# A change to a kernel

A Trainium2 kernel in raw Bass. Each change is traced through the code before it is run; then its result is given, and at the end why.

## The inputs

From the reference program:

~~~python
kernel_name = 'mk_gnn_preln_d1_gnn_r32_a49891'
_drawn_inputs = setup_inputs
def setup_inputs(seed: int=0):
    np.random.seed(seed)
    _w = jnp.asarray
    def _rec_inputs():
        import jax
        import jax.numpy as jnp
        _gk = jax.random.key(seed)
        x = -0.0006008 + 1.001 * jax.random.normal(jax.random.fold_in(_gk, 1), (3125, 256), jnp.float32)
        src = jax.random.randint(jax.random.fold_in(_gk, 2), (50000,), 0, 3125, jnp.int32)
        dst = jnp.minimum((3125 * jax.random.uniform(jax.random.fold_in(_gk, 3), (50000,)) ** 2.0).astype(jnp.int32), 99999)
        _o = jnp.argsort(dst, stable=True)
        src = src[_o]
        dst = dst[_o]
        return (x, src, dst)
    x, src, dst = _rec_inputs()
    def _L0_gnn_setup():
        import jax, jax.numpy as jnp
        import numpy as np
        N_NODES = 10000
        N_EDGES = 10000
        IN_CH = 256
        LATENT = 128
        OUT_CH = 256
        def _glorot(key, fan_in, fan_out):
            s = jnp.sqrt(2.0 / (fan_in + fan_out)).astype(jnp.float32)
            return jax.random.normal(key, (fan_in, fan_out), dtype=jnp.float32) * s
        def _sage_conv(x, src, dst, Wl, Wr, b):
            n = x.shape[0]
            agg = jax.ops.segment_sum(x[src], dst, num_segments=n)
            deg = jax.ops.segment_sum(jnp.ones_like(dst, dtype=x.dtype), dst, num_segments=n)
            mean = agg / jnp.maximum(deg, 1.0)[:, None]
            return mean @ Wl + x @ Wr + b
        key = jax.random.key(seed)
        ks = jax.random.split(key, 16)
        x = jax.random.normal(ks[0], (N_NODES, IN_CH), dtype=jnp.float32)
        edge_index = jax.random.randint(ks[1], (2, N_EDGES), 0, N_NODES, dtype=jnp.int64)
        dims = [(IN_CH, 2 * LATENT), (2 * LATENT, LATENT), (LATENT, 2 * LATENT), (2 * LATENT, OUT_CH)]
        params = {}
        for i, (fi, fo) in enumerate(dims, start=1):
            params[f'Wl{i}'] = _glorot(ks[2 + 3 * (i - 1)], fi, fo)
            params[f'Wr{i}'] = _glorot(ks[3 + 3 * (i - 1)], fi, fo)
            params[f'b{i}'] = jnp.zeros((fo,), dtype=jnp.float32)
        return {'x': x, 'edge_index': edge_index, **params}
    _L0_gnn_all = _L0_gnn_setup()
    _L0_gnn_in = {k: v for k, v in _L0_gnn_all.items() if k in ('Wl1', 'Wr1', 'b1', 'Wl2', 'Wr2', 'b2', 'Wl3', 'Wr3', 'b3', 'Wl4', 'Wr4', 'b4')}
    del _L0_gnn_all
    return {'x': x, 'src': src, 'dst': dst, 'L0_gnn_Wl1': _L0_gnn_in['Wl1'], 'L0_gnn_Wr1': _L0_gnn_in['Wr1'], 'L0_gnn_b1': _L0_gnn_in['b1'], 'L0_gnn_Wl2': _L0_gnn_in['Wl2'], 'L0_gnn_Wr2': _L0_gnn_in['Wr2'], 'L0_gnn_b2': _L0_gnn_in['b2'], 'L0_gnn_Wl3': _L0_gnn_in['Wl3'], 'L0_gnn_Wr3': _L0_gnn_in['Wr3'], 'L0_gnn_b3': _L0_gnn_in['b3'], 'L0_gnn_Wl4': _L0_gnn_in['Wl4'], 'L0_gnn_Wr4': _L0_gnn_in['Wr4'], 'L0_gnn_b4': _L0_gnn_in['b4']}
def setup_inputs(seed=0):
    import zlib
    import numpy as np
    out = dict(_drawn_inputs(seed))
    spreads = {'L0_gnn_b1': (0.0, 0.1),
     'L0_gnn_b2': (0.0, 0.1),
     'L0_gnn_b3': (0.0, 0.1),
     'L0_gnn_b4': (0.0, 0.1)}
    factors = {}
    for name, (base, spread) in spreads.items():
        noise = np.random.default_rng([zlib.crc32(name.encode()), seed]).standard_normal(out[name].shape)
        drawn = base * np.exp(spread * noise) if base else spread * noise
        out[name] = jnp.asarray(drawn.astype(out[name].dtype))
    for name, factor in factors.items():
        out[name] = (out[name] * factor).astype(out[name].dtype)
    return out
~~~

## The kernel

This version passes the check below. Parts that the changes do not touch are left out, as marked.

~~~python
import concourse.bass as bass
from concourse import mybir
from contextlib import ExitStack, contextmanager
class Order:
    def __init__(self, engine, semaphore):
        self.engine, self.semaphore, self.count, self.before = engine, semaphore, 0, 0
    def after(self, instruction):
        instruction.then_inc(self.semaphore, 1)
        self.count += 1
        self.engine.wait_ge(self.semaphore, self.before + self.count)
    @contextmanager
    def rounds(self, done_rounds, per_round, n_rounds):
        start = self.count
        self.before, self.count = done_rounds * per_round + start, 0
        yield
# ... lines 16 to 22 stand in the diff
    E = src.shape[0]
    F2 = Wl2.shape[1]
    NT = -(-N // P)
    TAIL = N - (NT - 1) * P
    TPC = 4
    CH = TPC * P
    NFULL = (NT - 1) // TPC
    NCH = NFULL + 1
    assert NFULL * TPC == NT - 1 and 0 < TAIL <= P
    ET = -(-E // P)
    EG = -(-ET // P)
    WIN = 8
    PAIRS = -(-N // (2 * WIN))
    NWIN = 2 * PAIRS
    WPC = CH // WIN
    WTAIL = NWIN - NFULL * WPC
    KEYS = WIN * NT
    NPAD = NWIN * WIN
    PAD_DST = NPAD - 1
    assert PAD_DST >= N
    WCOLS = 4
    WP = NWIN // WCOLS
    assert WP * WCOLS == NWIN and WP <= P
    RING = 6
    BATCH = 4
    STEPS = ([21, 11, 9, 8, 7, 6, 6, 6] + [5] * 8 + [4] * 8 + [3] * 104 + [2] * NWIN)[:NWIN]
    def pairs_of(c):
        return list(range(c * WPC // 2, min((c + 1) * WPC // 2, PAIRS)))
    def steps_of(pairs):
        return sum(STEPS[2 * w] + STEPS[2 * w + 1] for w in pairs)
    ORDER = [NFULL - 1, NFULL] + list(range(NFULL - 2, -1, -1))
    assert NCH % 2 == 1 and NCH >= 5
    DUE = {-1: ORDER[0:1], 0: ORDER[1:3], **{q: [ORDER[q + 1]] for q in range(2, NCH - 2)}}
    FILLS = {q: [w for c in DUE.get(q, []) for w in pairs_of(c)] for q in range(-1, NCH)}
    spread = pairs_of(ORDER[-1])
    even = sum(steps_of(FILLS[q] + spread * (q == 0)) for q in range(0, NCH)) / (NCH - 2)
    for q in [0] + list(range(2, NCH - 2)):
        more = []
        while steps_of(FILLS[q] + more + spread[-1:]) <= even:
            more.insert(0, spread.pop())
        FILLS[q] += more
    FILLS[NCH - 2] = spread
    DUE[NCH - 2] = [ORDER[-1]]
    FILL = [w for q in range(-1, NCH) for w in FILLS[q]]
# ... lines 67 to 72 stand in the diff
        at = HOT_AT[w // 2] + STEPS[w - 1] * (w % 2)
        if not RUNS or RUNS[-1][2] != STEPS[w] or RUNS[-1][0] + RUNS[-1][1] != w:
            RUNS.append([w, 0, STEPS[w], at])
        RUNS[-1][1] += 1
    TRAILING = 0.1
    def script(q):
        events, left, total = [], list(FILLS[q]), steps_of(FILLS[q])
        for k in range(NT):
            if q >= 0:
                events.append(("sum", k))
            while left and total - steps_of(left) < total * (1 - TRAILING) * (k + 1) / NT:
                events.append(("window", left.pop(0)))
            if k == NT - 1:
                events.append(("summed", k))
# ... lines 87 to 91 left out
    TCOLS = (ET + max(STEPS) + BATCH + 1) // 2 * 2
    H0_SCALE = 2048.0
    FP16_ROOM = 32768.0
    EPS = 1e-5
    FAR = 1024.0
    ctx = ExitStack()
    with ctx:
        def sb(name, shape, dt):
            return ctx.enter_context(nc.sbuf_tensor(name, shape, dt))
        def pb(name, shape, dt):
            return ctx.enter_context(nc.psum_tensor(name, shape, dt))
        def sem(name):
            return ctx.enter_context(nc.semaphore(name))
        counts = sb("counts", [P, NT, NPAD], f16)
# ... lines 106 to 120 stand in the diff
        b4rows = late[:, 2 * D + 2 * F2:2 * D + 2 * F2 + D]
        plan = sb("plan", [1, NWIN, 2], i32)
        heavy = sb("heavy", [1, NCH], i32)
        W14 = sb("W14", [P, 2, 2, D], f32)
        Wl2_sb = sb("Wl2_sb", [P, 2, F2], f32)
        aggT = sb("aggT", [P, 2, CH], f32)
        selfT = sb("selfT", [P, 2, CH], f32)
        newT = sb("newT", [P, 2, CH], f32)
        partsT = sb("partsT", [P, 2, CH], f16)
        newH = sb("newH", [P, TPC, 2, D], f16)
        rdeg = sb("rdeg", [P, CH], f32)
        ident16 = sb("ident16", [P, P], f16)
        ident32 = sb("ident32", [P, P], f32)
        ones16 = sb("ones16", [P, P], f16)
        bT = sb("bT", [P, 5], f32)
        scale = sb("scale", [P, 3], f32)
        unscale = sb("unscale", [P, 4], f32)
        stats = sb("stats", [P, TPC, 6], f32)
        moments = sb("moments", [P, TPC, 2], f32)
        rstd = sb("rstd", [P, NCH, TPC], f32)
# ... lines 141 to 148 stand in the diff
            def take(*shape):
                size = 1
                for n in shape:
                    size *= n
                r = next(r for r in room if r[1] + size <= r[2])
                at = counts[:, r[0], :].bitcast(f32)[:, r[1]:r[1] + size]
                r[1] += size
                if len(shape) == 2:
                    at = at.rearrange("p (a b) -> p a b", a=shape[0])
                if len(shape) == 3:
                    at = at.rearrange("p (a b c) -> p a b c", a=shape[0], b=shape[1])
                return at
            return take
        XROWS = NCH
        x_in = [region(0, ORDER[2] * CH, [c])(TPC, D) for c in range(NCH)]
        lasting = region(CH, ORDER[2] * CH, range(XROWS, XROWS + 8))
        scratch = taker([[k, (ORDER[2] * CH if k < XROWS + 8 else 0) // 2, NPAD // 2] for k in range(NT)])
        meets = scratch(WCOLS * EG * P // 2).bitcast(f16).rearrange("p (h t) -> p h t", h=WCOLS)
        meets_b = scratch(WCOLS * EG * P // 2).bitcast(f16).rearrange("p (h t) -> p h t", h=WCOLS)
        picked = scratch(WCOLS * EG * P // 2).bitcast(f16).rearrange("p (h t) -> p h t", h=WCOLS)
        step_number = scratch(NSTEPS)
        step_win_key = scratch(NSTEPS)
        step_tile = scratch(NSTEPS)
        chosen = [scratch(NSTEPS) for _ in range(EG)]
        src_rows = scratch(EG, P).bitcast(i32)
        dst_rows = scratch(EG, P).bitcast(i32)
        tile_rows = scratch(EG, P).bitcast(i32)
        within_rows = scratch(EG, P).bitcast(i32)
        dst_f = scratch(EG, P)
        tile_f = scratch(EG, P)
        within_f = scratch(EG, P)
        key_f = scratch(EG, P)
        tile_up = scratch(EG * P // 2).bitcast(f16)
        tile_down = scratch(EG * P // 2).bitcast(f16)
        span = scratch(2, EG)
        win_first = scratch(WCOLS)
        win_last = scratch(WCOLS)
        lo_far = scratch(WCOLS)
        lo = scratch(WCOLS)
        hi = scratch(WCOLS)
        tile_number = scratch(EG)
        W3s = [lasting(D) for _ in range(2)]
        Wr2s = lasting(2, F2)
        ones32 = lasting(P)
        bias_rows = [lasting(D) for _ in range(3)]
        planning = region(CH + 2 * D, ORDER[2] * CH, range(XROWS + 2, XROWS + 8))
        lo_row = planning(NWIN)
        more_tiles = planning(NWIN)
        rounds_i = more_tiles.bitcast(i32)
        rounds_f = planning(NWIN)
        heavy_up = planning(NWIN)
        steps_row = planning(NWIN)
        place_up = planning(NWIN)
        heavy_f = planning(NCH)
        wsq1 = [lasting(2, D) for _ in range(2)]
        wsq2 = [lasting(2, F2) for _ in range(2)]
        wsq3 = [lasting(D) for _ in range(2)]
        norm1 = [lasting(D) for _ in range(2)]
        norm2 = [lasting(F2) for _ in range(2)]
        norm3 = [lasting(D) for _ in range(2)]
        bound = lasting(D)
        bound_b = lasting(D)
        sq_row = lasting(D)
        rownorm = lasting(4)
        tops = lasting(3)
        window_ps = pb("window_ps", [P, 2, 512], f32)
        degree_ps = pb("degree_ps", [P, 512], f32)
        agg_ps = pb("agg_ps", [P, 2, 512], f32)
        lin_ps = pb("lin_ps", [P, 2, 512], f32)
        turn_ps = pb("turn_ps", [P, 2 * TPC, P], f16)
        rdeg_d = nc.dram_tensor("rdeg_d", [1, NCH * CH], f32, kind="Internal").ap()
        hT_d = [nc.dram_tensor(f"hT{i}_d", [P, 2, NCH * CH], f32, kind="Internal").ap() for i in range(4)]
        H_d = [None] + [nc.dram_tensor(f"H{i}_d", [P, NT, 2 * w], f16, kind="Internal").ap()
# ... lines 222 to 254 left out
        hot_made = sem("hot_made")
        hot_used = sem("hot_used")
# ... lines 257 to 280 left out
        turn_copied = [sem(f"turn_copied_{i}") for i in L]
        H_stored = [sem(f"H_stored_{i}") for i in L]
        narrow_done = sem("narrow_done")
        summed = sem("summed")
        H_loaded = [sem(f"H_loaded_{i}") for i in range(NCH)]
        x4_loaded = sem("x4_loaded")
        x4_biased = sem("x4_biased")
        out_made = sem("out_made")
        out_stored = sem("out_stored")
        AGG = [0, 2, 1, 1, 2]
        SELF = [0, 2, 2, 1, 2]
        NEW = [0, 2, 1, 2, 2]
        TURNS = [0, 1, 1, 2, 0]
# ... lines 294 to 300 stand in the diff
        LAST = (TAIL, 1)
        def newH_flat(width):
            return newH[:, :, :, :].rearrange("p t h f -> p (t h f)")[:, 0:TPC * width].rearrange(
                "p (t w) -> p t w", t=TPC)
        def chunk_at(q):
            return ORDER[q] if isinstance(q, int) else q * -1 + NFULL
        def size_of(c):
            return LAST if isinstance(c, int) and c == NFULL else FULL
        def both(q, full, last):
            return full * q - (full - last if not isinstance(q, int) or q > 1 else 0)
        def over_places(eng, do):
            do(1, 1)
            do(2, 0)
# ... lines 314 to 316 left out
        def chunk_cols(c, n):
            return bass.ds(c * CH, n)
# ... lines 319 to 323 left out
        def _(sp):
# ... lines 325 to 362 left out
            small(bT[:, 0:2], b1.rearrange("(k p) -> p k", p=P), True)
            small(bT[:, 2:3], b2.rearrange("(k p) -> p k", p=P), True)
            small(bT[:, 3:5], b3.rearrange("(k p) -> p k", p=P), True)
            for i, b in enumerate((b1, b2, b3)):
                small(bias_rows[i][:, 0:b.shape[0]],
                      b.rearrange("(o n) -> o n", o=1).broadcast_to([P, b.shape[0]]))
            assert nw == NW
            for c in range(NCH):
                store_h0T(c)
            for l in (1, 2, 3, 4):
# ... lines 373 to 378 left out
                def load_rdeg(q):
                    c = chunk_at(q)
                    n, t = size_of(c)
                    sp.dma_start(rdeg[:, 0:n], rdeg_d[0:1, chunk_cols(c, n)].broadcast_to([P, n])
# ... lines 383 to 394 left out
                def store_H(q):
# ... lines 396 to 398 left out
                    sp.dma_start(H_d[l][:, bass.ds(c * TPC, t), :], newH_flat(2 * F2 * TURNS[l])[:, 0:t, :]
                                 ).then_inc(H_stored[l], 16)
                def store_out(q):
# ... lines 402 to 404 left out
                    o = newT[:, :, :].rearrange("p a b -> p (a b)").rearrange("p (t f) -> p t f", t=TPC)
# ... lines 406 to 417 left out
                def after(q, last=False):
                    sp.wait_ge(lin_done[l], both(q + 1, LIN[l], 1 if l == 4 else LIN[l]))
                    if not last:
# ... lines 421 to 424 left out
                    if l < 4:
                        store_new(q)
                        if l == 1 and not last:
                            store_rdeg(q + 1)
                        store_H(q)
                    else:
                        store_out(q)
                        if not last:
# ... lines 433 to 440 left out
                if l == 2:
# ... lines 442 to 444 left out
                    sp.dma_start(b4rows, b4.rearrange("(o n) -> o n", o=1).broadcast_to([P, D])
# ... lines 446 to 456 left out
                if l < 4:
# ... lines 458 to 460 left out
                    for c in ORDER[:-1]:
                        a, b = c * TPC, c * TPC + size_of(c)[1]
                        sp.dma_start(H_to[:, a:b, :], H_d[l][:, a:b, :]).then_inc(H_loaded[c], 16)
                after(NCH - 1, last=True)
                if l < 4:
                    sp.wait_ge(H_stored[l], 16 * NCH)
                    a = ORDER[-1] * TPC
                    sp.dma_start(H_to[:, a:a + TPC, :], H_d[l][:, a:a + TPC, :]).then_inc(H_loaded[ORDER[-1]], 16)
            sp.wait_ge(out_stored, 16 * NCH)
        @block.gpsimd
        def _(pool):
            order = Order(pool, pool_order)
            nc.gpsimd.memset(src_rows[:, EG - 1, :], 0).then_inc(pads_set, 1)
            nc.gpsimd.memset(dst_rows[:, EG - 1, :], PAD_DST).then_inc(pads_set, 1)
            order.after(nc.gpsimd.memset(ident32[:, :], 0.0))
            nc.gpsimd.affine_select(out=ident32[:, :], in_=ident32[:, :], compare_op=ALU.not_equal,
                                    fill=1.0, base=0, pattern=[[-1, P]], channel_multiplier=1
                                    ).then_inc(consts_made, 1)
            made = 1
            assert made == CONSTS_TURN
            def numbers(ap, pattern, base=0, rows=0):
                nonlocal made
                made += 1
                nc.gpsimd.iota(ap, pattern=pattern, base=base, channel_multiplier=rows,
                               allow_small_or_imprecise_dtypes=True).then_inc(consts_made, 1)
            def fill(ap, value):
                nonlocal made
                made += 1
                nc.gpsimd.memset(ap, value).then_inc(consts_made, 1)
            fill(eps[:, :], EPS)
            numbers(win_first, [[WIN * WP, WCOLS]], rows=WIN)
            numbers(win_last, [[WIN * WP, WCOLS]], base=WIN - 1, rows=WIN)
            numbers(tile_up, [[1, EG * P]], base=1)
            numbers(tile_down, [[-1, EG * P]], base=int(FAR))
            numbers(tile_number, [[P, EG]], rows=1)
            assert made == CONSTS_RANGE
            for w, n, k, at in RUNS:
                cols = slice(at, at + n * k)
                numbers(step_number[:, cols], [[0, n], [1, k]])
                numbers(step_win_key[:, cols], [[-KEYS, n], [0, k]], base=-KEYS * w)
                numbers(steps_row[:, w:w + n], [[0, n]], base=k)
# ... lines 502 to 509 stand in the diff
            fill(ones16[:, :], 1.0)
            fill(ones32, 1.0)
            fill(unscale[:, 0:1], 1.0 / H0_SCALE)
            pool.wait_ge(consts_made, made)
            made += 1
            nc.gpsimd.tensor_copy(ident16[:, :], ident32[:, :]).then_inc(consts_made, 1)
            assert made == CONSTS, (made, CONSTS)
            pool.wait_ge(late_loaded, LATE)
            def bias_x(q):
                n, t = size_of(chunk_at(q))
                pool.wait_ge(x4_loaded, 16 * (q + 1))
                for i in range(t):
                    q = P if n == CH else n
# ... lines 523 to 528 left out
        def heavy_group(q):
            return (hots_after(q) // RING + 1) % 2
        def heavy_windows(eng, c, regs, do):
# ... lines 532 to 534 left out
            with eng.If(n_heavy > 0):
                with eng.Fori(0, n_heavy) as i:
                    w = (c * WPC + i).with_bounds(min_val=0, max_val=NWIN - 1)
                    eng.load(regs[1:3], plan[0:1, bass.ds(w, 1), :])
                    do(w, eng.snap(regs[1], min_val=0, max_val=ET + max(STEPS)),
                       eng.snap(regs[2], min_val=1, max_val=ET))
        @block.vector
        def _(dve):
# ... lines 543 to 553 left out
            v.scalar_tensor_tensor(out=key_f, in0=dst_f, scalar=float(NT), in1=tile_f, op0=ALU.mult,
                                   op1=ALU.add).then_inc(edge_rows_ready, 1)
            def h0_moments(c):
                n, t = size_of(c)
                dve.wait_ge(x_loaded[c], 16)
                for i in range(t):
                    order.after(v.bn_stats(stats[:, i, :], x_in[c][:, i, :])) if i == t - 1 else v.bn_stats(
                        stats[:, i, :], x_in[c][:, i, :])
                if c > 0:
                    dve.wait_ge(root_made, c)
                for i in range(t):
                    v.bn_aggr(moments[:, i, :], stats[:, i, :]).then_inc(moments_made, 1)
            def h0_shift(c):
                n, t = size_of(c)
                dve.wait_ge(root_made, c + 1)
                order.after(v.reciprocal(rstd[:, c, 0:t], rstd[:, c, 0:t]))
                v.scalar_tensor_tensor(out=shift[:, c, 0:t], in0=moments[:, 0:t, 0], scalar=-1.0,
                                       in1=rstd[:, c, 0:t], op0=ALU.mult, op1=ALU.mult).then_inc(shift_made, 1)
            def h0_rest(c):
                n, t = size_of(c)
                dve.wait_ge(h0_high, c + 1)
                tiles = slice(c * TPC, c * TPC + t)
# ... lines 576 to 584 left out
            v.tensor_copy(edge_key, window_ps[:, 0, 0:TCOLS]).then_inc(edge_tables, 1)
            v.tensor_copy(edge_src, window_ps[:, 1, 0:TCOLS]).then_inc(edge_tables, 1)
            dve.wait_ge(spans_turned, 1)
            dve.wait_ge(consts_made, CONSTS_RANGE)
# ... lines 589 to 598 left out
            order.after(v.tensor_tensor(meets[tiles], meets_b[tiles], tile_down[0:WP, 0:ET].unsqueeze(1).broadcast_to(
# ... lines 600 to 606 left out
            v.tensor_copy(lo_row, degree_ps[:, 0:NWIN]).then_inc(lo_copied, 1)
            dve.wait_ge(lo_copied, 1)
            dve.wait_ge(consts_made, CONSTS)
            for w, n, k, at in RUNS:
                cols = slice(at, at + n * k)
                ins = v.tensor_tensor(step_tile[:, cols].rearrange("p (n k) -> p n k", k=k),
                                      lo_row[:, w:w + n].unsqueeze(2).broadcast_to([P, n, k]),
                                      step_number[:, cols].rearrange("p (n k) -> p n k", k=k), ALU.add)
            order.after(ins)
            for g in range(EG):
                ins = v.tensor_scalar(chosen[g], step_tile, tile_number[:, g:g + 1], None, ALU.is_equal)
            ins.then_inc(steps_chosen, 1)
            order.after(v.tensor_tensor(picked[tiles], meets_b[tiles], tile_up[0:WP, 0:ET].unsqueeze(1).broadcast_to(
                [WP, WCOLS, ET]), ALU.mult))
            v.tensor_reduce(out=hi[0:WP, :], in_=picked[tiles], axis=AX.X, op=ALU.max).then_inc(ranges_found, 1)
            def plan_heavy():
                dve.wait_ge(ranges_turned, 2)
                order.after(v.tensor_tensor(more_tiles, degree_ps[:, 0:NWIN], lo_row, ALU.subtract))
                order.after(v.tensor_tensor(more_tiles, more_tiles, steps_row, ALU.subtract))
                v.tensor_tensor(plan[0:1, :, 0], lo_row[0:1, :], steps_row[0:1, :], ALU.add).then_inc(plan_made, 1)
                order.after(v.tensor_scalar(rounds_f, more_tiles, float(BATCH - 1), float(BATCH), ALU.add, ALU.max))
# ... lines 628 to 635 left out
                order.after(v.tensor_single_scalar(rounds_i[0:1, :], rounds_i[0:1, :], BATCH.bit_length() - 1,
# ... lines 637 to 641 left out
            for a in range(2):
                dve.wait_ge(steps_turned, a + 1)
                for at in range(0, NSTEPS, 512):
                    n = min(512, NSTEPS - at)
                    ps = (agg_ps, window_ps)[a][:, at // 512, 0:n]
                    if a == 0:
                        ins = v.tensor_copy(step_src[:, at:at + n], ps)
                    else:
                        ins = v.tensor_tensor(step_key[:, at:at + n], ps, step_win_key[:, at:at + n], ALU.add)
# ... lines 651 to 683 left out
            def bound_h3():
# ... lines 685 to 687 left out
                order.after(v.tensor_scalar(bound, bound, rownorm[:, 3:4], None, ALU.mult))
                with_bias(D, 2)
                order.after(v.tensor_reduce(out=tops[:, 2:3], in_=bound, axis=AX.X, op=ALU.max))
                order.after(v.tensor_scalar(tops, tops, 1e-30, 1.0 / FP16_ROOM, ALU.max, ALU.mult))
                order.after(v.reciprocal(tops, tops))
                order.after(v.tensor_single_scalar(scale[:, :].bitcast(i32), tops.bitcast(i32), 0x7F800000,
                                                   ALU.bitwise_and))
                v.reciprocal(unscale[:, 1:4], scale[:, :]).then_inc(scales_made, 1)
            regs = [dve.alloc_register(f"dve_plan{i}") for i in range(3)]
            batches = dve.alloc_register("dve_batches")
            dve.reg_mov(batches, 0)
            def window(w):
                for at in range(HOT_AT[w], HOT_AT[w] + steps_of([w])):
                    group = at // RING
# ... lines 702 to 714 stand in the diff
                done = hots_after(q)
                dve.wait_ge(hot_used, done)
                def rounds(w, first, n):
                    with dve.Fori(0, n) as r:
# ... lines 719 to 729 stand in the diff
                for c in DUE[q]:
                    heavy_windows(dve, c, regs, rounds)
                dve.wait_ge(batch_used, dve.snap(batches, min_val=0, max_val=NWIN * ET) + 1)
            def scale_agg(l, q, bank):
                n, t = size_of(chunk_at(q))
                if l > 1:
                    dve.wait_ge(rdeg_loaded[l], 16 * (q + 1))
                if not isinstance(q, int) or q > 0:
                    dve.wait_ge(lin_done[l], both(q, LIN[l], 1 if l == 4 else LIN[l]))
                for h in range(AGG[l]):
                    dve.wait_ge(agg_done[l], AGG[l] * q + h + 1)
                    v.scalar_tensor_tensor(out=aggT[:, h, 0:n], in0=(agg_ps, window_ps)[bank][:, h, 0:n],
                                           scalar=unscale[:, l - 1:l], in1=rdeg[:, 0:n], op0=ALU.mult,
                                           op1=ALU.mult).then_inc(agg_scaled[l], 1)
            def low_part(l, q, h):
                n, t = size_of(chunk_at(q))
                dve.wait_ge(high_done[l], TURNS[l] * q + h + 1)
                v.scalar_tensor_tensor(out=partsT[:, 1, 0:n], in0=(lin_ps if l == 1 else newT)[:, h, 0:n],
                                       scalar=scale[:, l - 1:l], in1=partsT[:, 0, 0:n], op0=ALU.mult,
# ... lines 749 to 800 left out
            def add_out(q):
                n, t = size_of(chunk_at(q))
                dve.wait_ge(x4_biased, both(q + 1, TPC, 1))
# ... lines 804 to 806 left out
                o = newT[:, :, :].rearrange("p a b -> p (a b)").rearrange("p (t f) -> p t f", t=TPC)
                for g, (at, k) in enumerate(((0, 2), (2, 2)) if n == CH else ((0, 1),)):
                    dve.wait_ge(lin_done[4], both(q, 2, 1) + g + 1)
                    v.tensor_tensor(o[0:rows_, at:at + k, :],
                                    lin_ps[0:rows_, g, 0:k * D].rearrange("p (t f) -> p t f", t=k),
                                    x4[0:rows_, at:at + k, :], ALU.add).then_inc(out_made, 1)
# ... lines 813 to 830 left out
        def _(act):
# ... lines 832 to 834 left out
            def h0_root(c):
                n, t = size_of(c)
                act.wait_ge(moments_made, TPC * c + t)
                a.activation(rstd[:, c, 0:t], moments[:, 0:t, 1], ACT.Sqrt, bias=eps[:, 0:1]).then_inc(root_made, 1)
            def h0_relu(c):
                n, t = size_of(c)
                act.wait_ge(shift_made, c + 1)
                for i in range(t):
                    a.activation(x_in[c][:, i, :], x_in[c][:, i, :], ACT.Relu, bias=shift[:, c, i:i + 1],
                                 scale=rstd[:, c, i:i + 1]).then_inc(h0_made, 1)
                act.wait_ge(h0_made, TPC * c + t)
                a.activation(H[:, c * TPC:c * TPC + t, 0, :], x_in[c][:, 0:t, :], ACT.Copy, scale=H0_SCALE
# ... lines 847 to 850 left out
                if c > 0:
                    act.wait_ge(hT_stored[0], 16 * c)
                a.activation(newT[:, 1, 0:t * P], lin_ps[:, 1, 0:t * P], ACT.Copy).then_inc(h0T_copied, 1)
            def norms(i):
                into, width = ((norm1, D), (norm2, F2), (norm3, D))[i]
                act.wait_ge(squares_summed, i + 1)
                for j in range(2):
                    ins = a.activation(into[j], lin_ps[:, i % 2, j * width:(j + 1) * width], ACT.Sqrt)
                ins.then_inc(norms_made, 1)
            def root_row(i):
                act.wait_ge(rows_summed, i + 1)
                a.activation(rownorm[:, 2 * i + 1:2 * i + 2], rownorm[:, 2 * i:2 * i + 1], ACT.Sqrt
                             ).then_inc(rows_rooted, 1)
# ... lines 864 to 870 stand in the diff
            act.reg_mov(done_heavy, 0)
            def heavy_of(q):
# ... lines 873 to 879 stand in the diff
                    heavy_windows(act, c, regs, store)
            def relu(l, q):
                n, t = size_of(chunk_at(q))
                bias = {1: 0, 2: 2, 3: 3}[l]
                if not isinstance(q, int) or q > 0:
                    act.wait_ge(hT_stored[l], 16 * q)
                    act.wait_ge(low_done[l], TURNS[l] * q)
                for h in range(NEW[l]):
                    if l == 2:
                        act.wait_ge(summed, q + 1)
                        source = newT[:, 1, 0:n]
                    else:
                        act.wait_ge(lin_done[l], NEW[l] * q + h + 1)
                        source = lin_ps[:, h, 0:n]
                    a.activation(newT[:, h, 0:n], source, ACT.Relu, bias=bT[:, bias + h:bias + h + 1]
                                 ).then_inc(relu_done[l], 1)
            def high_part(l, q, h):
# ... lines 897 to 903 left out
                a.activation(partsT[:, 0, 0:n], (lin_ps if l == 1 else newT)[:, h, 0:n], ACT.Copy,
                             scale=scale[:, l - 1:l]).then_inc(high_done[l], 1)
# ... lines 906 to 911 left out
            act.wait_ge(step_tables, 2 * -(-NSTEPS // 512))
# ... lines 913 to 951 left out
        def _(pe):
# ... lines 953 to 955 left out
            for a in range(2):
                for g in range(EG):
                    last = m(lin_ps[:, a, g * P:(g + 1) * P], span[:, a, g:g + 1].broadcast_to([P, P]), ident32[:, :],
                             start=True, stop=True)
            last.then_inc(spans_turned, 1)
            for a, rows_ in enumerate((within_f, key_f)):
                pe.wait_ge(edge_rows_ready, a + 1)
                for g in range(EG):
                    last = nc.tensor.transpose(window_ps[:, 1 - a, g * P:(g + 1) * P], rows_[:, g, :], ident32[:, :])
                last.then_inc(edges_turned, 1)
            def turn_range(column):
                for h in range(WCOLS):
                    last = m(degree_ps[:, h * WP:(h + 1) * WP], column[0:WP, h:h + 1].broadcast_to([WP, P]),
                             ident32[0:WP, 0:WP], start=True, stop=True)
                last.then_inc(ranges_turned, 1)
            pe.wait_ge(ranges_found, 1)
            turn_range(lo)
            def h0_turn(c):
                n, t = size_of(c)
                pe.wait_ge(h0_made, TPC * c + t)
                if c > 0:
                    pe.wait_ge(h0T_copied, 2 * c)
                for f in range(2):
                    for i in range(t):
                        last = nc.tensor.transpose(lin_ps[:, f, i * P:(i + 1) * P],
                                                   x_in[c][:, i, f * P:(f + 1) * P], ident32[:, :])
                    last.then_inc(h0_turned, 1)
            pe.wait_ge(steps_chosen, 1)
            pe.wait_ge(edge_tables, 2)
            for a, rows_ in enumerate((within_f, key_f)):
                for at in range(0, NSTEPS, 512):
                    n = min(512, NSTEPS - at)
                    for g in range(EG):
                        last = m((agg_ps, window_ps)[a][:, at // 512, 0:n], rows_[:, g, :], chosen[g][:, at:at + n],
                                 start=(g == 0), stop=(g == EG - 1))
                last.then_inc(steps_turned, 1)
# ... lines 992 to 995 left out
            pe.wait_ge(consts_made, CONSTS)
            def squares(i):
# ... lines 998 to 1003 left out
                for j in range(2):
                    for k in range(halves):
                        last = m(lin_ps[:, i % 2, j * width:(j + 1) * width], ones32,
                                 sq[j][:, k, :] if halves == 2 else sq[j], start=(k == 0), stop=(k == halves - 1))
                last.then_inc(squares_summed, 1)
            def open_window(bank):
                m(window_ps[:, bank, 2 * KEYS:2 * KEYS + 2], ones16[:, :], ones16[:, 0:2], start=True, stop=False)
            def close_window(bank, done):
                m(window_ps[:, bank, 2 * KEYS:2 * KEYS + 2], ones16[:, :], ones16[:, 0:2], start=False,
                  stop=True).then_inc(done, 1)
            def window(w):
                at = FILL_AT[w]
                if at >= 2:
                    pe.wait_ge(window_stored, at - 1)
                open_window(at % 2)
# ... lines 1019 to 1026 stand in the diff
            batches = pe.alloc_register("pe_batches")
            done_heavy = pe.alloc_register("pe_heavy")
            pe.reg_mov(batches, 0)
            pe.reg_mov(done_heavy, 0)
            pe.sem_inc(batch_used, 1)
            pe.sem_inc(heavy_stored, 1)
            def heavy_of(q):
                if not DUE.get(q):
                    return
                pe.wait_ge(window_stored, filled_after(q))
# ... lines 1037 to 1048 stand in the diff
                    close_window(0, heavy_counted)
                    pe.reg_add(done_heavy, done_heavy, 1)
                for c in DUE[q]:
                    heavy_windows(pe, c, regs, add)
                pe.wait_ge(heavy_stored, pe.snap(done_heavy, min_val=0, max_val=NWIN) + 1)
            def lin(l, q):
                n, t = size_of(chunk_at(q))
                pe.wait_ge(agg_scaled[l], AGG[l] * (q + 1))
                pe.wait_ge(self_loaded[l], 16 * (q + 1))
                if l == 4:
                    if not isinstance(q, int) or q > 0:
                        pe.wait_ge(out_made, both(q, 2, 1))
                    for g in range(2 if n == CH else 1):
                        for i in range(2 if n == CH else 1):
# ... lines 1063 to 1066 left out
                            for j, (h, w) in enumerate(ops):
                                last = m(lin_ps[0:rows_, g, i * D:(i + 1) * D], h, w, start=(j == 0),
                                         stop=(j == len(ops) - 1))
                        last.then_inc(lin_done[4], 1)
# ... lines 1071 to 1073 left out
                for h in range(1 if l == 2 else 2):
                    cols = slice(h * P, (h + 1) * P)
                    if l == 1:
                        ops = [(W14[:, 0, k, cols], aggT[:, k, 0:n]) for k in range(2)]
                        ops += [(W14[:, 1, k, cols], selfT[:, k, 0:n]) for k in range(2)]
                    elif l == 2:
                        ops = [(Wr2_sb[:, k, :], selfT[:, k, 0:n]) for k in range(2)]
                    else:
                        ops = [(W3[:, 0, cols], aggT[:, 0, 0:n]), (W3[:, 1, cols], selfT[:, 0, 0:n])]
                    for i, (w, r) in enumerate(ops):
                        last = m(lin_ps[:, h, 0:n], w, r, start=(i == 0), stop=(i == len(ops) - 1))
                    last.then_inc(lin_done[l], 1)
            def narrow(q):
                n, t = size_of(chunk_at(q))
                pe.wait_ge(relu_done[1], 2 * (q + 1))
                for k in range(2):
                    last = m(lin_ps[:, 0, 0:n], Wl2_sb[:, k, :], newT[:, k, 0:n], start=(k == 0), stop=(k == 1))
                last.then_inc(narrow_done, 1)
            def turn(l, q, h):
# ... lines 1093 to 1097 left out
                for i in range(t):
                    for part in range(2):
                        last = nc.tensor.transpose(turn_ps[0:rows_, 2 * i + part, :],
                                                   partsT[:, part, i * P:i * P + rows_], ident16[:, :])
                last.then_inc(turned[l], 1)
            def add_sources(l, q, bank, k, first, final):
# ... lines 1104 to 1106 left out
                for h in range(AGG[l]):
                    for part in range(2):
                        last = m((agg_ps, window_ps)[bank][:, h, 0:n], H_of[:, k, part, h * P:(h + 1) * P],
                                 counts[:, k, chunk_cols(c, n)], start=first and part == 0,
                                 stop=final and part == 1)
                    if final:
                        last.then_inc(agg_done[l], 1)
            def add_degrees(q, k):
                c = chunk_at(q)
                n, t = size_of(c)
                last = m(degree_ps[:, 0:n], ones16[:, :], counts[:, k, chunk_cols(c, n)], start=(k == 0),
                         stop=(k == NT - 1))
                if k == NT - 1:
                    last.then_inc(degree_done, 1)
            pe.wait_ge(step_tables, 2 * -(-NSTEPS // 512))
# ... lines 1122 to 1128 left out
            for q in range(NCH):
# ... lines 1130 to 1133 left out
                for kind, k in script(q):
# ... lines 1135 to 1138 left out
                    for d in range(2 * k, min(2 * k + 2, NT)):
                        add_degrees(q, d)
                    add_sources(1, q, 0, k, k == 0, k == NT - 1)
# ... lines 1142 to 1153 left out
            for l in (2, 3, 4):
# ... lines 1155 to 1160 left out
                def place(q, bank):
# ... lines 1162 to 1164 left out
                    for k in range(NT):
                        add_sources(l, q, bank, k, k == 0, k == NT - 1)
# ... lines 1167 to 1169 left out
                tiles = [(c, k) for c in ORDER for k in range(c * TPC, min((c + 1) * TPC, NT))]
                for i, (c, k) in enumerate(tiles):
                    pe.wait_ge(H_loaded[c], 16 * (l - 1))
                    add_sources(l, 0, 0, k, i == 0, i == NT - 1)
# ... lines 1174 to 1180 left out
def kernel(**inputs):
# ... lines 1182 to 1191 left out
    args.append(nc.dram_tensor("out_0_dram", inputs['x'].shape, _mybir.dt.float32, kind="ExternalOutput").ap())
# ... lines 1193 to 1195 left out
~~~

## The check

Each version is built for the chip and then run in the instruction-level simulator with its race detector on. The run must end, and the outputs must be finite and agree with the reference within bounds. A version can fail by a data race, a semaphore race, a deadlock, NaN or inf, wrong values, a read of memory that it has not written, or a refusal by the build. The simulator fills memory that was never written with NaN and refuses most reads of bytes that still belong to an earlier tile.

## Change 1, to the kernel above

~~~diff
--- before.py
+++ after.py
@@ -16,7 +16,7 @@
         assert self.count == per_round, (self.count, per_round)
         self.before, self.count = 0, start + per_round * n_rounds
 def sage_stack_kernel(nc, x, src, dst, Wl1, Wr1, b1, Wl2, Wr2, b2, Wl3, Wr3, b3, Wl4, Wr4, b4, out):
-    f32, f16, i32 = mybir.dt.float32, mybir.dt.float16, mybir.dt.int32
+    f32, f16, bf16, i32 = mybir.dt.float32, mybir.dt.float16, mybir.dt.bfloat16, mybir.dt.int32
     ALU, ACT, AX = mybir.AluOpType, mybir.ActivationFunctionType, mybir.AxisListType
     P = 128
     N, D = x.shape
@@ -67,6 +67,7 @@
     FILL_AT = {w: i for i, w in enumerate(FILL)}
     HOT_AT = {w: steps_of(FILL[:FILL_AT[w]]) for w in FILL}
     NSTEPS = -(-sum(STEPS) // RING) * RING
+    assert KEYS <= 256 and P <= KEYS
     assert NSTEPS <= 1024
     RUNS = []
     for w in (2 * pair + half for pair in FILL for half in range(2)):
@@ -106,15 +107,15 @@
         H = sb("H", [P, NT, 2, D], f16)
         Hn = H[:, :, :, :].rearrange("p t h f -> p (t h f)")[:, 0:NT * 2 * F2].rearrange(
             "p (t h f) -> p t h f", t=NT, h=2)
-        sizes = [2 * P * RING, RING * KEYS, P * RING, TCOLS, NSTEPS, 2 * TCOLS, 2 * NSTEPS]
+        sizes = [2 * P * RING, 2 * KEYS * RING, KEYS * RING, TCOLS, NSTEPS, 2 * TCOLS, NSTEPS]
         early = sb("early", [P, sum(sizes)], f16)
         place = [sum(sizes[:i]) for i in range(len(sizes) + 1)]
         part = [early[:, place[i]:place[i + 1]] for i in range(len(sizes))]
         hot_src = part[0].rearrange("p (g n r) -> p g n r", g=2, r=RING)
-        hot_key = part[1].rearrange("p (r n) -> p r n", r=RING)
-        src_numbers = part[2].rearrange("p (n r) -> p n r", r=RING)
-        edge_src, step_src = part[3], part[4]
-        edge_key, step_key = part[5].bitcast(f32), part[6].bitcast(f32)
+        hot_key = part[1].rearrange("p (g n r) -> p g n r", g=2, r=RING)
+        numbers_to = part[2].bitcast(bf16).rearrange("p (n r) -> p n r", r=RING)
+        edge_src, step_src, step_key = (part[i].bitcast(bf16) for i in (3, 4, 6))
+        edge_key = part[5].bitcast(f32)
         late = early[:, 0:2 * (2 * D + 2 * F2 + D)].bitcast(f32)
         W3 = late[:, 0:2 * D].rearrange("p (a n) -> p a n", a=2)
         Wr2_sb = late[:, 2 * D:2 * D + 2 * F2].rearrange("p (k n) -> p k n", k=2)
@@ -141,8 +142,7 @@
         shift = sb("shift", [P, NCH, TPC], f32)
         eps = sb("eps", [P, 1], f32)
         upper = newH[:, TPC // 2:TPC, :, :].rearrange("p t h f -> p (t h f)")
-        key_numbers = upper[:, 0:KEYS]
-        win_key = upper[:, KEYS:KEYS + 2 * NWIN].bitcast(f32)
+        win_key = upper[:, 0:2 * NWIN].bitcast(f32)
         def region(first, last, rows_):
             return taker([[k, first // 2, last // 2] for k in rows_])
         def taker(room):
@@ -294,7 +294,7 @@
         LIN = [0, 2, 1, 2, 2]
         NW = 12
         CONSTS_TURN, CONSTS_RANGE = 1, 7
-        CONSTS = CONSTS_RANGE + 9 + 3 * len(RUNS) + 2
+        CONSTS = CONSTS_RANGE + 8 + 3 * len(RUNS) + 2
         LATE = 16 * 6
         x4 = newH[:, :, :, :].rearrange("p t h f -> p (t h f)").bitcast(f32).rearrange("p (t f) -> p t f", t=TPC)
         FULL = (CH, TPC)
@@ -502,8 +502,7 @@
             idle = slice(sum(STEPS), NSTEPS)
             fill(step_tile[:, idle], 0.0)
             fill(step_win_key[:, idle], -float(KEYS * NWIN))
-            numbers(src_numbers, [[1, P], [0, RING]])
-            numbers(key_numbers, [[1, NT], [NT, WIN]])
+            numbers(numbers_to, [[1, KEYS], [0, RING]])
             numbers(win_key, [[-KEYS, NWIN]])
             numbers(place_up[:, 0:NFULL * WPC], [[0, NFULL], [1, WPC]], base=1)
             numbers(place_up[:, NFULL * WPC:], [[1, WTAIL]], base=1)
@@ -702,13 +701,12 @@
                     if at % RING == 0:
                         if group >= 2:
                             dve.wait_ge(hot_used, (group - 1) * RING)
-                        v.tensor_tensor(hot_src[:, group % 2, :, :], src_numbers,
+                        v.tensor_tensor(hot_src[:, group % 2, :, :], numbers_to[:, 0:P, :],
                                         step_src[:, at:at + RING].unsqueeze(1).broadcast_to([P, P, RING]),
                                         ALU.is_equal)
-                    if at >= RING:
-                        dve.wait_ge(hot_used, at - RING + 1)
-                    v.tensor_scalar(hot_key[:, at % RING, :], key_numbers, step_key[:, at:at + 1], None,
-                                    ALU.is_equal).then_inc(hot_made, 1)
+                        v.tensor_tensor(hot_key[:, group % 2, :, :], numbers_to,
+                                        step_key[:, at:at + RING].unsqueeze(1).broadcast_to([P, KEYS, RING]),
+                                        ALU.is_equal).then_inc(hot_made, 1)
             def heavy_of(q):
                 if not DUE.get(q):
                     return
@@ -719,11 +717,11 @@
                         made = dve.snap(batches, min_val=0, max_val=NWIN * ET)
                         dve.wait_ge(batch_used, made + 1)
                         tile = (first + BATCH * r).with_bounds(min_val=0, max_val=TCOLS - BATCH)
-                        v.tensor_tensor(hot_src[:, heavy_group(q), :, 0:BATCH], src_numbers[:, :, 0:BATCH],
+                        v.tensor_tensor(hot_src[:, heavy_group(q), :, 0:BATCH], numbers_to[:, 0:P, 0:BATCH],
                                         edge_src[:, bass.ds(tile, BATCH)].unsqueeze(1).broadcast_to(
                                             [P, P, BATCH]), ALU.is_equal)
                         for j in range(BATCH):
-                            last = v.tensor_scalar(hot_key[:, j, :], key_numbers, edge_key[:, bass.ds(tile + j, 1)],
+                            last = v.tensor_scalar(hot_key[:, heavy_group(q), :, j], numbers_to[:, :, 0], edge_key[:, bass.ds(tile + j, 1)],
                                                    win_key[:, bass.ds(w, 1)], ALU.subtract, ALU.is_equal)
                         last.then_inc(batch_made, 1)
                         dve.reg_add(batches, batches, 1)
@@ -864,7 +862,7 @@
             def store_window(w):
                 act.wait_ge(window_counted, FILL_AT[w] + 1)
                 a.activation(counts[:, :, 2 * w * WIN:2 * (w + 1) * WIN].rearrange("p t (a w) -> p a t w", a=2),
-                             window_ps[:, FILL_AT[w] % 2, 0:2 * KEYS].rearrange("p (a t w) -> p a t w", a=2, w=WIN),
+                             window_ps[:, FILL_AT[w] % 2, 0:2 * KEYS].rearrange("p (a w t) -> p a t w", a=2, w=WIN),
                              ACT.Copy).then_inc(window_stored, 1)
             regs = [act.alloc_register(f"act_plan{i}") for i in range(3)]
             done_heavy = act.alloc_register("act_heavy")
@@ -873,7 +871,7 @@
                 def store(w, first, n):
                     act.wait_ge(heavy_counted, act.snap(done_heavy, min_val=0, max_val=NWIN) + 1)
                     a.activation(counts[:, :, bass.ds(w * WIN, WIN)],
-                                 window_ps[:, 0, 0:KEYS].rearrange("p (t w) -> p t w", w=WIN),
+                                 window_ps[:, 0, 0:KEYS].rearrange("p (w t) -> p t w", w=WIN),
                                  ACT.Copy).then_inc(heavy_stored, 1)
                     act.reg_add(done_heavy, done_heavy, 1)
                 for c in DUE.get(q, []):
@@ -1019,8 +1017,9 @@
                 for i in range(steps_of([w])):
                     k = HOT_AT[w] + i
                     cols = slice(0, KEYS) if i < STEPS[2 * w] else slice(KEYS, 2 * KEYS)
-                    pe.wait_ge(hot_made, k + 1)
-                    m(window_ps[:, at % 2, cols], hot_src[:, k // RING % 2, :, k % RING], hot_key[:, k % RING, :],
+                    if k % RING == 0:
+                        pe.wait_ge(hot_made, k // RING + 1)
+                    m(window_ps[:, at % 2, cols], hot_src[:, k // RING % 2, :, k % RING], hot_key[:, k // RING % 2, :, k % RING],
                       start=False, stop=False).then_inc(hot_used, 1)
                 close_window(at % 2, window_counted)
             regs = [pe.alloc_register(f"pe_plan{i}") for i in range(3)]
@@ -1037,12 +1036,12 @@
                 def add(w, first, n):
                     pe.wait_ge(heavy_stored, pe.snap(done_heavy, min_val=0, max_val=NWIN) + 1)
                     open_window(0)
-                    m(window_ps[:, 0, 0:KEYS].rearrange("p (t w) -> p t w", w=WIN), ident16[:, :],
+                    m(window_ps[:, 0, 0:KEYS].rearrange("p (w t) -> p t w", w=WIN), ident16[:, :],
                       counts[:, :, bass.ds(w * WIN, WIN)], start=False, stop=False)
                     with pe.Fori(0, n):
                         pe.wait_ge(batch_made, pe.snap(batches, min_val=0, max_val=NWIN * ET) + 1)
                         for j in range(BATCH):
-                            last = m(window_ps[:, 0, 0:KEYS], hot_src[:, heavy_group(q), :, j], hot_key[:, j, :], start=False,
+                            last = m(window_ps[:, 0, 0:KEYS], hot_src[:, heavy_group(q), :, j], hot_key[:, heavy_group(q), :, j], start=False,
                                      stop=False)
                         last.then_inc(batch_used, 1)
                         pe.reg_add(batches, batches, 1)
~~~

### Trace

1. Hunks in the diff's order.
 - A `bf16` name is added.
 - `assert KEYS <= 256 and P <= KEYS` is added.
 - `early` is repartitioned: `hot_key` becomes [2, KEYS, RING], `numbers_to` replaces `src_numbers`, and `edge_src`, `step_src`, `step_key` become bf16.
 - `key_numbers` goes; `win_key` moves to the start of `upper` in `newH`.
 - `CONSTS` loses one.
 - The Pool iotas: one in place of two.
 - DVE `window`: both one-hots are made per group; `hot_made` rises once per group; one `hot_used` wait goes.
 - DVE heavy batches write `hot_key[:, heavy_group(q), :, j]`.
 - ScalarE stores read the window in PSUM as (w t).
 - PE `window`: a wait per group and a new `hot_key` index.
 - PE heavy: a strided seed output and a new `hot_key` index.

2. Numbers. N=3125 gives NT=25, TAIL=53, NFULL=6, NCH=7. E=50000 gives ET=391, EG=4. PAIRS=196, NWIN=392, KEYS=200, NPAD=3136. The steps sum to 74+40+32+312+2·264=986, so NSTEPS=990. TCOLS=(391+21+4+1)//2·2=416. The new assert holds: 200 ≤ 256 and 128 ≤ 200.

3. Layout of `early`. The sizes are 1536, 2400, 1200, 416, 990, 832, 990, a sum of 8364 f16. `edge_key` starts at 6542, which is even, so its f32 bitcast is 4-byte aligned. `step_key` starts at 7374 and holds exactly NSTEPS bf16. `late` covers columns 0 to 2047: `hot_src` and the first 512 columns of `hot_key`, the same two buffers as before. `numbers_to` starts at 3936, outside `late`. The wait before loading `late` is in left-out lines.

4. Does SBUF still hold it? `early` was 7722 columns, so it grows by 1284 bytes per partition. The bytes: counts 156800, H 25600, early 16728, plan 3136, heavy 28, W14 4096, Wl2_sb 1024, aggT, selfT and newT 12288, partsT 2048, newH 4096, rdeg 2048, ident16, ident32 and ones16 1024, and bT, scale, unscale, stats, moments, rstd, shift, eps 20+12+16+96+32+112+112+4=404. The total is 229320. The Trainium skill's SBUF page gives 224 KiB active, 229376 bytes, so 56 bytes remain with exact packing. The ≈208 KiB usable figure cannot bind here, since the earlier version already takes 228036 and is built. Rounding each tensor to 16 bytes adds 40 and still fits; rounding each to 32 adds 120 and gives 229440, over by 64. The allocator's rounding for these tensors is not printed. This stays open as a risk.

5. `win_key` in `newH`: `upper` is 2·2·256=1024 f16 columns. `win_key` takes 0:784, where the old pair took 984. Its writer is `numbers(win_key, [[-KEYS, NWIN]])`, and DVE reads it after `dve.wait_ge(consts_made, CONSTS)`. Closed.

6. The `CONSTS` count. After CONSTS_RANGE come 3 per run, two idle fills, `numbers_to`, `win_key`, two `place_up`, `ones16`, `ones32`, `unscale`, and `ident16`: 9+1=10 besides the runs. The constant gives 8+2=10. The builder's `assert made == CONSTS` agrees, and the `consts_made` waits are met.

7. Does bf16 lose a match? `numbers_to` holds 0 to 199 and within-tile sources hold 0 to 127; integers to 256 are exact in bf16. `step_key` is the key minus 200·w and may lie far outside the window. Values 200 to 255 stay exact, larger ones round to at least 256, and negative ones stay negative, so none can round into 0..199. The heavy path keeps `edge_key` and `win_key` in f32: number − edge_key == −200w, all integers below 2^24, with both pointer scalars of one dtype as the DVE page asks. Exact.

8. The key order. `key_f` is dst·NT + tile, so the window-relative key is 25·w_in + t. The old iota `[[1, NT], [NT, WIN]]` placed t outside and w inside. The new one is the identity, so column c is key c, layout (w t). Both ScalarE stores read `"p (w t) -> p t w"` or its two-window form with strides 200, 1, 25. Column 1·25+3 goes to `counts[:, 3, ...+1]`, the right node. The heavy seed writes `counts` p t w into the same transposed view. All readers changed together.

9. Legality of the seed matmul: output steps 1 over 25 and 25 over 8, 200 columns inside one bank. The PSUM page says a strided output sets bits only on the columns it addresses; here all 200 are addressed. `open_window` with `start=True` at columns 400:402 clears the bank's bits first, so the seed overwrites and batches add. PE operands `hot_src` and `hot_key` stay f16 in SBUF; the stride of 6 elements costs only speed.

10. DVE against PE, first trips. At 0, group 0: `hot_src[0]`, then `hot_key[0]` with `hot_made`=1. At 6, group 1 gives `hot_made`=2 without a wait, in slot 1. At 12, group 2 waits `hot_used` ≥ 6, meaning all six matmuls of group 0; the TensorE page says matmuls complete in program order. Slot 0 is then free in both buffers. The removed wait guarded a ring of six single columns; the group wait now covers them.
 PE waits `hot_made` ≥ k//6+1 at k=0, 6, 12. A window of 4 steps starting at k=32 needs no new wait until 36, since group 5 was waited for at 30. Middle trip k=492: group 82, wait 83, slot 0.

11. Is `hot_src` covered by the increment on the later `hot_key` instruction? Both are DVE writes, and the PSUM page calls the VectorE queue strict FIFO. The signalling instruction follows the `hot_src` one in the queue and runs the same kind of two-input stream. Closed.

12. Last trip: group 164 is made at 984 and reads `step_src` and `step_key` 984 to 989. Columns 986 to 989 are written because the table loops run `range(0, NSTEPS, 512)` over 990, with `step_tile` and `step_win_key` idle columns filled. PE uses only k=984 and 985. No unwritten read.

13. Can a group half consumed be destroyed by heavy batches? Take done=100: group 16 is live in slot 0 for steps 100 and 101. `heavy_group` is (16+1)%2=1, holding group 15, and `dve.wait_ge(hot_used, done)` proves it consumed. With done=102, group 16 was consumed and sits in slot 0; heavy picks (17+1)%2=0. Group 17 then takes slot 1. `hot_key` now needs this same protection, since it is made a group ahead, and the new index gives it. The closing `batch_used` wait in DVE's `heavy_of` orders the next normal write into that slot after PE's heavy reads. Four of the six columns are written and the same four read.

14. Operands of the DVE compares: two bf16 SBUF inputs, all starting at partition 0, and f16 output of shapes [128,128,6] and [128,200,6]. The broadcast is a zero step in a middle dimension, as in the old `hot_src` compare. With both inputs in quadrant 0, the hang rule for differing quadrants does not apply.

15. Weighing. Values, semaphores, slot reuse and const counts close. The riskiest new access is `hot_key` made a group ahead while heavy batches share it, closed by `hot_key[:, heavy_group(q), :, j]` together with `dve.wait_ge(hot_used, done)`. The one open fault would be a refusal for space: 56 bytes remain and it depends on rounding not shown. The printed sizes fit, so the forecast is a pass with that reservation.

Verdict before the run: it passes the check (chance of passing: 66 in 100).

### Result

The version was refused by the build.

~~~text
AssertionError: ran out of SBUF while allocating tensor ident32 (dt.float32[128, 128]); need 512B, have 32B (base=229312, top=229344)
  line 1192, in kernel: sage_stack_kernel(nc, *args)
  line 134, in sage_stack_kernel: ident32 = sb("ident32", [P, P], f32)
  line 101, in sb: return ctx.enter_context(nc.sbuf_tensor(name, shape, dt))
~~~

## Trying a fix

The build places tensors in order and stops at `ident32`: it needs 512B, base 229312 leaves 32B below top 229344. Taking 32B rounding, which the message's addresses suggest, `ident32` and the tensors after it need 1280 bytes, so the layout is 1248 over. Step 4 left space open, but its exact sum sat 1152 below where the allocator stands. The change's `sizes` set it off: double-buffered `hot_key` and a `numbers_to` of KEYS columns per ring place lift `early` from 7722 to 8364 columns, 1280 bytes after rounding; the old layout had 32 spare. A repair in `early` alone must drop at least 620 columns. `RING = 4` shrinks all three ring buffers, keeps both grouped bf16 compares with their packed innermost dimension, still holds `BATCH`, and keeps group starts even.

~~~diff
--- before.py
+++ after.py
@@ -44,5 +44,5 @@
     WP = NWIN // WCOLS
     assert WP * WCOLS == NWIN and WP <= P
-    RING = 6
+    RING = 4
     BATCH = 4
     STEPS = ([21, 11, 9, 8, 7, 6, 6, 6] + [5] * 8 + [4] * 8 + [3] * 104 + [2] * NWIN)[:NWIN]
~~~

`NSTEPS` becomes 988 and `early` 1024+1600+800+416+988+832+988 = 6648 columns, 13312 rounded bytes, 3424 fewer, leaving about 2176. `edge_key` starts at even column 4828; `late` ends at 2048, before `numbers_to` at 2624. The last group covers 984 to 987, all filled. Waits and slots all follow `RING`, and heavy batches fill exactly four places. The risk is a left-out line tied to six, or a numerical or race fault that the refusal hid. Chance of passing: 85 in 100.

The patched version passed the check.

The run confirms that the smaller layout builds and that the grouped compares pass in the simulator; the patched version was not run on a chip. The patch cures the fault: `early` really shrinks. It gives up groups of six, so one-hots are made only four steps at a time, with more compares and waits. Its "exact sum sat 1152 below" is off: 1152 holds for the sum padded to 32 bytes; unpadded, the gap is 1164.

## Why change 1 failed

The deciding rule comes from the message: the SBUF tensors, each with its padding and on top of whatever is already placed, must end at or below the printed top. Before the change these lines were protected only by a margin: the same arithmetic ends the earlier version at 229312, so every tensor through `eps` still fitted. The 1152 bytes beyond the printed tensors have an owner that is not printed.

On a chip. The build refuses this version, so no program exists and nothing reaches a chip.

The trace in hindsight. Step 4 formed the right total, 229320, and found that padding to 32 bytes overshoots 229376 by 64. It then left this "open as a risk", and step 15 forecast a pass on "The printed sizes fit". It named exact packing as a condition of the 56 spare bytes; what went unchecked was that they also presuppose an allocator base of zero and a limit of exactly 229376.

Several small tensors, such as `eps` at 4 bytes and `scale` at 12, make the padding large beside that slack. If the padding is 32 bytes, as the printed addresses suggest, it alone refuses the kernel, but only at `shift`: padded, the printed tensors through `ident32` end at 228672. That the build stops at `ident32` takes the 1152 bytes as well. The further 1152 bytes, and the top 32 below the SBUF page's 224 KiB, could not be read from the printed lines.

Step 11 rests on queue order for two VectorE writes; that the first has completed when the second signals is likely, not shown by the sentence it cites. The refused version never ran. The patched version passed with the accesses of steps 5 to 14 in place, but with groups of four, so the trips counted in steps 10, 12 and 13 were not run as written.

To carry over. When a change enlarges an SBUF tensor in a kernel that is within a few hundred bytes of the limit, add the sizes padded per tensor, on top of whatever is already placed, and treat a sum above the top as a refusal; slack under exact packing that is smaller than the padding of the small tensors means the same.
